# A change to a kernel

A Trainium2 kernel in raw Bass. Each change is traced through the code before it is run; then its result is given, and at the end why.

## The inputs

From the reference program:

~~~python
kernel_name = 'mk_decoder_preln_d1_seqx_r4_f0c10a'
~~~

The reference program's inputs, by name, type and shape:

~~~text
x: float32 [8, 256, 512]
ctx_2048: float32 [8, 256, 512]
mask_BxS2_if1: int32 [8, 256]
L0_attn_w_qkv: float32 [1536, 512]
L0_attn_w_swiglu: float32 [4096, 512]
L0_attn_w_out: float32 [512, 2048]
L0_xattn_w_q: float32 [512, 512]
L0_xattn_w_k: float32 [128, 512]
L0_xattn_w_v: float32 [128, 512]
L0_xattn_w_o: float32 [512, 512]
L0_xattn_b_o: float32 [512]
L0_ffn_gate_w: float32 [8, 512]
L0_ffn_w1: float32 [8, 256, 512]
L0_ffn_w2: float32 [8, 512, 256]
L0_ffn_w3: float32 [8, 256, 512]
L0_ffn_ws1: float32 [256, 512]
L0_ffn_ws2: float32 [512, 256]
L0_ffn_ws3: float32 [256, 512]
~~~

## The kernel

This version passes the check below. Parts that the changes do not touch are left out, as marked.

~~~python
from contextlib import ExitStack
import concourse.bass as bass
from concourse import mybir
from concourse.alu_op_type import AluOpType as ALU
ACT = mybir.ActivationFunctionType
AX = mybir.AxisListType
F32 = mybir.dt.float32
F32R = mybir.dt.float32r
U32 = mybir.dt.uint32
I32 = mybir.dt.int32
P = 128
D = 512
KB = D // P
BATCH, SEQ = 8, 256
TPB = SEQ // P
TILES = BATCH * TPB
DFF = 2048
GROUP = 256
JB = GROUP // P
MLP_GROUPS = DFF // GROUP
EXPERTS = 8
CHUNK = 512
CHUNKS = BATCH * SEQ // CHUNK
TPC = CHUNK // P
PIECE_A = 1024
SLOT = (2 * JB * KB + JB * KB) * P
HEADS, KVG, HD = 32, 8, 16
PAIRS = KVG // 2
PT_PLACES = 6
UNITS = 3 * KVG
LN_EPS = 1e-5
RMS_EPS = 1.1920929e-07
MASKED = -1e37
SLOT_QKV, SLOT_MLP, SLOT_X = 0, 2, 2 + MLP_GROUPS
SLOT_O = SLOT_X + 1
SLOT_MOE = SLOT_X + 2
SLOTS = SLOT_MOE + 1 + EXPERTS
def after(eng, sem, value):
    if not (isinstance(value, int) and value <= 0):
        eng.wait_ge(sem, value)
PIECES = {1: "n10", 2: "kv", 3: "hT0", 4: "k4T0", 5: "n11", 6: "hT1", 7: "k4T1", 8: "q0", 9: "n00",
          10: "oT0", 11: "oT1", 12: "q4T00", 13: "q4T01", 14: "q4T02", 15: "q4T03", 16: "q1", 17: "wo0",
          18: "n01", 19: "wo1", 20: "q4T10", 21: "q4T11", 22: "q4T12", 23: "q4T13"}
def piece_side(name):
    if name[0] == "n":
        return "own" if name[1] == "0" else "out"
    return "out" if name[:2] in ("oT", "wo") else "in"
ORDER = list(PIECES.values())
PIECE_BANKS = 2
IN_BANK = [len(ORDER[k::PIECE_BANKS]) for k in range(PIECE_BANKS)]
def piece_turn(name, b):
    at = ORDER.index(name)
    return at % PIECE_BANKS, IN_BANK[at % PIECE_BANKS] * (b + 1) + at // PIECE_BANKS
def place_a(b_parity, tt):
    return b_parity if tt == 0 else 2
def unit_of(u):
    quad, r = divmod(u, UNITS // 2)
    part, j = divmod(r, 4)
    return 4 * quad + j, range(4) if part == 0 else range(2 * part - 2, 2 * part), int(part > 0)
QUAD_ENDS = (3, 11, 15, 23)
def hold(eng, sem, value, settled):
    eng.wait_ge(sem, value)
    eng.sem_inc(settled, 1)
class Chain:
    def __init__(self, eng, sem, base=0, per=None, settled=None):
        self.eng, self.sem, self.base, self.n, self.per, self.settled = eng, sem, base, 0, per, settled
    def mark(self, ins):
        self.n += 1
        ins.then_inc(self.sem, 1)
        return self.n
    def wait(self, n):
        self.eng.wait_ge(self.sem, self.base + n)
        if self.settled is not None:
            self.eng.sem_inc(self.settled, 1)
    def link(self, ins):
        self.wait(self.mark(ins))
    def done(self):
        assert self.per is None or self.n == self.per, (self.n, self.per)
def decoder_layer(nc: bass.Bass, x, weights, ctx_t, mask, out):
    with ExitStack() as es:
        start = (nc.sbuf_base + 63) // 64 * 64
        place = [start]
        def at(name, shape, dt, off=None):
            size = 4
            for n in shape[1:]:
                size *= n
            if off is None:
                off = place[0]
                place[0] += (size + 31) // 32 * 32
            assert off + size <= nc.sbuf_usable_end, (name, off + size)
            return nc.alloc_sbuf_tensor_at(name, shape, dt, offset=off)
        acc = at("acc", [P, TILES, D], F32)
        feat_at = place[0]
        feat = at("feat", [P, 2, KB, BATCH * SEQ], F32R)
        wsplit = at("wsplit", [P, 2, 2, SLOT], F32R)
        raw0_at = place[0]
        wraw = at("wraw", [P, 2, SLOT], F32)
        raw1_at = raw0_at + 4 * SLOT
        ident = at("ident", [P, P], F32)
        tri = at("tri", [P, 2 * P], F32R)
        causal = at("causal", [P, SEQ], F32)
        half_neg = at("half_neg", [P, 4], F32)
        stats_d = at("stats_d", [P, TPC, 6], F32)
        mv_d = at("mv_d", [P, TPC, 2], F32)
        ln_d = at("ln_d", [P, TPC, 2], F32)
        iota8 = at("iota8", [P, EXPERTS], F32)
        comb = at("comb", [P, TILES, EXPERTS], F32)
        stats = at("stats", [P, TPB, 6], F32)
        mv = at("mv", [P, TPB, 2], F32)
        ln = at("ln", [P, TPB, 8], F32)
        rq = at("rq", [P, 8], F32)
        sums = at("sums", [P, 4], F32)
        temp_at = place[0]
        def region(first):
            place[0] = first
        hTa = at("hTa", [P, 2, 2, KB, P], F32R)
        wv_s = at("wv_s", [P, 3, 2, 2, D], F32R)
        wce = at("wce", [P, 2 * SEQ], F32)
# ... lines 119 to 166 left out
        ps = es.enter_context(nc.psum_tensor("ps", [P, 8, 512], F32))
        names = set()
        def sem(name):
            assert name not in names
            names.add(name)
            return es.enter_context(nc.semaphore(name))
# ... lines 173 to 195 left out
        def slot_block(p, part, at_, n):
            return wsplit[:, p, part, at_:at_ + n]
        @block.sync
        def _(sp):
# ... lines 200 to 225 left out
            sp.wait_ge(c["mask"], BATCH)
            k, n = piece_turn("k4T1", BATCH - 2)
            sp.wait_ge(piece_read[k], n + 1)
            sp.dma_start(wraw[:, 0, :], weights[SLOT_MOE]).then_inc(raw_loaded[0], 16)
            k, n = piece_turn("oT1", BATCH)
            sp.wait_ge(piece_read[k], n + 1)
            sp.dma_start(wraw[:, 1, :], weights[SLOT_MOE + 1]).then_inc(raw_loaded[1], 16)
# ... lines 233 to 245 left out
        def _(pool):
# ... lines 247 to 263 left out
            def split(p, n, base):
                hold(pool, raw_loaded[p], 16 * n, pool_held)
                if not isinstance(n, int) or n >= 1:
                    hold(pool, w_free[p], n, pool_held)
                nc.gpsimd.tensor_copy(wsplit[:, p, 0, :], wraw[:, p, :]).then_inc(split_self, 1)
                hold(pool, split_self, base + 1, pool_held)
                nc.gpsimd.tensor_tensor(out=wsplit[:, p, 1, :], in0=wraw[:, p, :], in1=wsplit[:, p, 0, :],
                                        op=ALU.subtract).then_inc(w_ready[p], 1)
            NORM_OPS, RMS_OPS = 10, 5
            PER_A = NORM_OPS + TPB * RMS_OPS
            def rstd_a(b, ch):
                hold(pool, a["stats"], b + 1, pool_held)
                m, v = mv[:, :, 0:1], mv[:, :, 1:2]
                L = [ln[:, :, i:i + 1] for i in range(8)]
                minus_half = half_neg[:, 0:TPB].rearrange("p (t o) -> p t o", o=1)
                def scaled(out_, in_, mul, add):
                    ch.mark(nc.gpsimd.tensor_scalar(out_, in_, mul, add, ALU.mult, ALU.add))
                def both(out_, in0, in1, op):
                    ch.mark(nc.gpsimd.tensor_tensor(out=out_, in0=in0, in1=in1, op=op))
# ... lines 283 to 300 left out
            def rms(t, i, ch):
                hold(pool, a["ssq"], 2 * t + i + 1, pool_held)
                ch.link(nc.gpsimd.tensor_scalar(rq[:, 2 + i:3 + i], sums[:, i:i + 1], 1.0 / D, RMS_EPS, ALU.mult, ALU.add))
                ch.link(nc.gpsimd.tensor_tensor(out=rq[:, i + 4 * (1 - i):i + 4 * (1 - i) + 1], in0=rq[:, 2 + i:3 + i], in1=half_neg[:, 0:1], op=ALU.pow))
                if i == 0:
                    ch.link(nc.gpsimd.tensor_scalar(rq[:, 0:1], rq[:, 4:5], -1.0, 0.0, ALU.mult, ALU.add))
                pool.sem_inc(a["rms"], 1)
            def batch_a(b, pb, last):
                ch = Chain(pool, a["pool"], b * PER_A + NORM_OPS, None, pool_held)
                for tt in range(TPB):
                    t = 2 * b + tt
                    rms(t, 0, ch)
                    if tt == 0 and not last:
                        rstd_a(b + 1, ch)
                    rms(t, 1, ch)
# ... lines 316 to 336 left out
            PER_C = 4 + 2 + 2
            def ctx_split(b, ch):
                hold(pool, c["ctx"], 16 * b + 16, pool_held)
                if not isinstance(b, int) or b >= 1:
                    hold(pool, c["kv_ps"], b, pool_held)
                ch.link(nc.gpsimd.tensor_copy(ctx_s[:, 0, :, :], ctx_raw[:, :, :]))
                ch.link(nc.gpsimd.tensor_tensor(out=ctx_s[:, 1, :, :], in0=ctx_raw[:, :, :], in1=ctx_s[:, 0, :, :], op=ALU.subtract))
                pool.sem_inc(c["ctx_s"], 1)
            def batch_c(b, last):
                first = isinstance(b, int) and b == 0
                ch = Chain(pool, c["pool"], 2 if first else (b - 1) * PER_C + 2 + (PER_C - 2), PER_C, pool_held)
                hold(pool, c["stats"], b + 1, pool_held)
# ... lines 349 to 354 left out
                for t in range(0 if first else TPB):
# ... lines 356 to 358 left out
                    pool.sem_inc(c["q4"], 1)
                if not last and not first:
                    ch.done()
            pool.wait_ge(mlp[0]["acc"], TPC * CHUNKS * MLP_GROUPS)
# ... lines 363 to 380 left out
        def three(pe, out_, w_hi, w_lo, m_hi, m_lo, first, last):
            nc.tensor.matmul(out_, w_hi, m_hi, start=first, stop=False)
            nc.tensor.matmul(out_, w_lo, m_hi, start=False, stop=False)
            return nc.tensor.matmul(out_, w_hi, m_lo, start=False, stop=last)
        def mlp_pe(pe, s_, groups, slot0, input_ready):
            first_parity = slot0 % 2
            def weights_of(g_par, part):
                return lambda at_, n: slot_block(g_par, part, at_, n)
            def up(s, par, ch, first_of_group, wait_n, static0, between=None):
                if first_of_group:
                    pe.wait_ge(w_ready[par], wait_n)
                for j in range(JB):
                    if not static0:
                        pe.wait_ge(s_["m"], JB * s + j - 1)
                    if input_ready is not None and isinstance(s, int) and s < CHUNKS:
                        pe.wait_ge(*input_ready(s))
                    for kind in range(2):
# ... lines 398 to 402 left out
                    mm.then_inc(s_["up"], 1)
                    if j == 0 and between:
                        between()
            def down(s, par, ch, static0):
# ... lines 407 to 420 left out
        def _(pe):
            pe.wait_ge(consts, 4)
            def transposes(b, tt):
                pe.wait_ge(a["h"], 2 * b + tt + 1)
                for k in range(KB):
                    tr = nc.tensor.transpose(ps[:, 7 * tt, k * P:(k + 1) * P], ha[:, k * P:(k + 1) * P], ident[:, :])
                tr.then_inc(a["hT_ps"], 1)
            def project(b, tt, i):
# ... lines 429 to 433 left out
                for k in range(KB):
                    col = (i * KB + k) * D
                    p, o = col // SLOT, col % SLOT
                    if isinstance(b, int) and t == 0:
                        pe.wait_ge(a["w_piece"], col // PIECE_A + 1)
                    mm = three(pe, ps[:, 1 + i, :], hTa[:, tt, 0, k, :], hTa[:, tt, 1, k, :],
# ... lines 440 to 491 left out
            def run_mlp(s_, groups, slot0, before_up):
                up, down = mlp_pe(pe, s_, groups, slot0, None)
                last_group = groups - 1
                def pair(s, r, g_static, n_expr, parity, last):
                    pass
                par0 = slot0 % 2
                n0 = slot0 // 2
                def steps(s0, count, slot_half, par_first, last, ch0=0):
                    for g in range(count):
                        par = (par_first + g) % 2
                        for ch in range(ch0, CHUNKS):
                            s = s0 + (g * CHUNKS + ch - ch0)
                            final = last and g == count - 1 and ch == CHUNKS - 1
                            if not final:
                                nch = (ch + 1) % CHUNKS
# ... lines 507 to 509 left out
                                up(s + 1, npar, nch, nch == 0, turn + 1, False)
                            down(s, par, ch, isinstance(s, int) and s == 0)
                            if ch == CHUNKS - 1:
                                pe.wait_ge(s_["down"], TPC * s + TPC)
# ... lines 514 to 528 left out
            run_b()
            def piece(name, b, sides):
                k, n = piece_turn(name, b)
                after(pe, piece_read[k], n)
                if piece_side(name) not in sides:
                    pe.sem_inc(piece_read[k], 1)
                    return
                bank = ps[:, 6 + k, :]
                def ready(other):
                    ko, no = piece_turn(other, b)
                    pe.wait_ge(piece_read[ko], no + 1)
                tt = int(name[3] if name[:2] == "q4" or name[:2] == "k4" else name[-1]) if name != "kv" else 0
                if name == "kv":
                    pe.wait_ge(c["ctx_s"], b + 2)
                    for t in range(TPB):
# ... lines 544 to 549 left out
                elif name[:3] == "k4T":
                    tt = int(name[3])
                    ready("kv")
                    for p in range(PAIRS):
                        tr = nc.tensor.transpose(bank[:, p * P:(p + 1) * P], k4[:, tt, 2 * p:2 * p + 2, :, :].rearrange("t g r d -> t (g r d)"),
# ... lines 555 to 559 left out
                        tr = nc.tensor.transpose(bank[:, kb * P:(kb + 1) * P], hc[:, kb * P:(kb + 1) * P], ident[:, :])
                    tr.then_inc(c["hT_ps"], 1)
                elif name[:3] == "q4T":
                    tt, r = int(name[3]), int(name[4])
                    pe.wait_ge(c["q4"], 2 * (b + 1) + tt + 1)
                    for i in range(4):
                        n = 4 * r + i
                        tr = nc.tensor.transpose(bank[:, i * P:(i + 1) * P], q4[:, 2 * n:2 * n + 2, :, :].rearrange("t h r d -> t (h r d)"),
                                                 ident[:, :])
                    tr.then_inc(c["q4T_ps"], 1)
                elif name[:1] == "q":
                    ready(f"hT{tt}")
                    for kb in range(KB):
                        mm = three(pe, bank, hTc[:, tt, 0, kb, :], hTc[:, tt, 1, kb, :],
                                   slot_block(0, 0, kb * D, D), slot_block(0, 1, kb * D, D), kb == 0, kb == KB - 1)
                    mm.then_inc(c["q_ps"], 1)
                elif name[0] == "n":
                    n = 4 * (b - int(name[1])) + 2 * int(name[1]) + tt
                    pe.wait_ge(c["o_raw"], n + 1)
                    for i in range(4):
                        tr = nc.tensor.transpose(bank[:, i * P:(i + 1) * P], o_raw[:, tt, i * P:(i + 1) * P], ident[:, :])
                    tr.then_inc(c["n_ps"], 1)
                elif name[:2] == "oT":
                    ready("n11")
                    for kb in range(KB):
                        tr = nc.tensor.transpose(bank[:, kb * P:(kb + 1) * P], o_tok[par(b, 1)][:, tt, kb * P:(kb + 1) * P], ident[:, :])
                    tr.then_inc(c["oT_ps"], 1)
                else:
                    ready(f"oT{tt}")
                    bo = KB * (D + EXPERTS)
                    nc.tensor.matmul(bank, tri[0:1, P:2 * P], wsplit[0:1, 1, 0, bo:bo + D], start=True, stop=False)
                    nc.tensor.matmul(bank, tri[0:1, P:2 * P], wsplit[0:1, 1, 1, bo:bo + D], start=False, stop=False)
                    for kb in range(KB):
                        mm = three(pe, bank, oT[:, tt, 0, kb, :], oT[:, tt, 1, kb, :],
                                   slot_block(1, 0, kb * D, D), slot_block(1, 1, kb * D, D), False, kb == KB - 1)
                    mm.then_inc(c["wo_ps"], 1)
            parity_now = [0]
            def par(b, back):
                return (parity_now[0] + back) % 2
            def scores(b, u):
                v, heads, tile = unit_of(u)
                after(pe, c["mx"], UNITS * b + u - 1)
                rows = slice(64 * (v % 2), 64 * (v % 2) + 64)
                w = P * (tile + 1)
                for n, i in enumerate(heads):
                    mm = nc.tensor.matmul(ps[:, u % 2, n * w:(n + 1) * w], q4T[rows, par(b, 0), 4 * (v // 2) + i, tile * P:(tile + 1) * P],
                                          k4T[rows, par(b, 0), v // 2, 0:w], start=True, stop=True)
                mm.then_inc(c["S"], 1)
            def probs_t(b, u):
                pe.wait_ge(c["P"], UNITS * b + u + 1)
                after(pe, c["PT"], UNITS * b + u - 1)
                for i in range(4):
                    tr = nc.tensor.transpose(ps[:, 2 + u % 2, i * P:(i + 1) * P], sc[:, u % 4, i * P:(i + 1) * P], ident[:, :])
                tr.then_inc(c["PT_ps"], 1)
            def attend(b, u, back):
                pe.wait_ge(c["PT"], UNITS * b + u + 4)
                if u % 12 in (0, 4):
                    ends = sum(u > e for e in QUAD_ENDS)
                    after(pe, c["o_raw"], 4 * b + ends - 1)
                _, heads, tile = unit_of(u)
                for m in range(tile + 1):
                    for j in range(4):
                        v = unit_of(u + j)[0]
                        p_in = pt[:, (u + j) % PT_PLACES, :].rearrange("p (n m t) -> p m n t", m=tile + 1, t=P)
                        mm = nc.tensor.matmul(ps[32 * j:32 * j + 32, 4 + tile, heads[0] * P:(heads[-1] + 1) * P],
                                              v32[:, par(b, back), m, v, :], p_in[:, m, :, :], start=(m == 0), stop=(m == tile))
                mm.then_inc(c["O"], 1)
            def pass_c(b, sides, units=UNITS):
                first = isinstance(b, int) and b == 0
                for u in range(UNITS):
                    if units:
                        for name in {0: ["q4T02", "q4T03"], 4: ["q4T12", "q4T13"]}.get(u, []):
                            k, n = piece_turn(name, b - 1)
                            pe.wait_ge(piece_read[k], n + 1)
                        scores(b, u)
                    if units or u < 3:
                        if u >= 2 or not first:
                            if units or u < 2:
                                probs_t(b, u - 2)
                        if u == 2 and not first:
                            attend(b - 1, UNITS - 4, 1)
                        if u >= 6 and u % 4 == 2:
                            attend(b, u - 6, 0)
                    if u in PIECES:
                        piece(PIECES[u], b, sides)
            pe.wait_ge(w_ready[0], SLOT_X // 2 + 1)
            pe.wait_ge(mlp[0]["acc"], TPC * CHUNKS * MLP_GROUPS)
            for name in ORDER:
                parity_now[0] = 1
                piece(name, -1, ("in",))
            parity_now[0] = 0
            pass_c(0, ("in", "own"))
            pe.wait_ge(w_ready[1], SLOT_X // 2 + 1)
            with pe.Fori(0, BATCH // 2 - 1) as i:
                for half in range(2):
                    parity_now[0] = (1 + half) % 2
                    pass_c(2 * i + (1 + half), ("in", "own", "out"))
            pe.sem_inc(w_free[0], 1)
            parity_now[0] = (BATCH - 1) % 2
            pass_c(BATCH - 1, ("own", "out"))
            parity_now[0] = BATCH % 2
            pass_c(BATCH, ("out",), 0)
            def hT_d(cc):
                if cc:
                    pe.wait_ge(d["copied"], cc)
                after(pe, mlp[1]["acc"], TPC * (cc - 2))
                for t in range(TPC):
                    pe.wait_ge(d["h"], TPC * cc + t + 1)
                    for k in range(KB):
                        tr = nc.tensor.transpose(ps[:, 4 + t, k * P:(k + 1) * P], hd[:, t, k * P:(k + 1) * P], ident[:, :])
                    tr.then_inc(d["hT_ps"], 1)
            def logits(cc):
                pe.wait_ge(d["hT"], TPC * (cc + 1))
                for k in range(KB):
                    for part in range(2):
                        mm = nc.tensor.matmul(ps[0:2 * EXPERTS, 7, :], router_w[:, k, :, :].rearrange("p a e -> p (a e)"),
                                              feat[:, part, k, cc * CHUNK:(cc + 1) * CHUNK], start=(k + part == 0), stop=(k + part == KB))
                mm.then_inc(d["logit"], 1)
            def logits_t(cc):
                pe.wait_ge(d["logits_f"], cc + 1)
                after(pe, mlp[1]["acc"], TPC * (cc - 2) + 1)
                for t in range(TPC):
                    tr = nc.tensor.transpose(ps[:, 4, t * 2 * EXPERTS:(t + 1) * 2 * EXPERTS], logits_f[:, t * P:(t + 1) * P],
                                             ident[0:2 * EXPERTS, 0:2 * EXPERTS])
                tr.then_inc(d["logit_ps"], 1)
            k, n = piece_turn("wo1", BATCH)
            pe.wait_ge(piece_read[k], n + 1)
            pe.wait_ge(d["router"], 1)
            pe.sem_inc(w_free[1], 1)
            s_ = mlp[1]
            up, down, steps = run_mlp(s_, 1 + EXPERTS, SLOT_MOE, lambda s, ch: None)
            hT_d(0)
            logits(0)
            logits_t(0)
            for cc in range(CHUNKS):
                more = cc + 1 < CHUNKS
                up(cc, 0, cc, cc == 0, SLOT_MOE // 2 + 1, cc == 0, (lambda: hT_d(cc + 1)) if more else None)
                if more:
                    logits(cc + 1)
                if cc:
                    pe.wait_ge(d["logits_f"], min(cc + 2, CHUNKS))
                    pe.wait_ge(d["copied"], min(cc + 1, CHUNKS))
                    down(cc - 1, 0, cc - 1, cc == 1)
                if more:
                    logits_t(cc + 1)
            steps(CHUNKS - 1, 1, SLOT_MOE // 2, 0, False, CHUNKS - 1)
            with pe.Fori(0, EXPERTS // 2 - 1) as i:
                steps(i * (2 * CHUNKS) + CHUNKS, 2, i + SLOT_MOE // 2, 1, False)
            i = EXPERTS // 2 - 1
            steps(i * 2 * CHUNKS + CHUNKS, 2, i + SLOT_MOE // 2, 1, True)
        def mlp_act(act, s_):
            def act_step(s, ch, static0, js=range(JB)):
                for j in js:
                    act.wait_ge(s_["up"], JB * s + j + 1)
                    nc.scalar.activation(sg[:, j, :], ps[:, 2 * j + 1, :], ACT.Silu).then_inc(s_["silu"], 1)
                    act.wait_ge(s_["m"], JB * s + j + 1)
                    if not (isinstance(s, int) and s < 2):
                        act.wait_ge(s_["down"], TPC * s - TPC)
                    nc.scalar.copy(m_s[:, ch % 2, 0, j, :], m_f[:, j, :]).then_inc(s_["hi"], 1)
            return act_step
        @block.scalar
        def _(act):
            def hT_hi(b, tt):
                t = 2 * b + tt
                act.wait_ge(a["hT_ps"], t + 1)
                after(act, a["v"], t - 1)
                nc.scalar.copy(hTa[:, tt, 0, :, :], ps[:, 7 * tt, :]).then_inc(a["hT_hi"], 1)
            def squares(b, pb, tt, i, out_):
                t = 2 * b + tt
                act.wait_ge(a[("q", "k")[i]], t + 1)
                nc.scalar.activation(out_, ps[:, 1 + i, :], ACT.Square, accum_out=sums[:, i:i + 1]).then_inc(a["ssq"], 1)
            def exp_q(b, pb, tt):
                t = 2 * b + tt
                after(act, a["scan"], 2 * b - 2 if tt == 0 else 2 * b)
                squares(b, pb, tt, 0, e_q[:, place_a(pb, tt), :])
                act.wait_ge(a["rms"], 2 * t + 1)
                nc.scalar.activation(e_q[:, place_a(pb, tt), :], ps[:, 1, :], ACT.Exp, scale=rq[:, 0:1]).then_inc(a["e"], 1)
            def exp_k(b, pb, tt, between=None):
                t = 2 * b + tt
                after(act, a["split"], t)
                squares(b, pb, tt, 1, w_k[:, :])
                if between:
                    between()
                act.wait_ge(a["rms"], 2 * t + 2)
                nc.scalar.activation(w_k[:, :], ps[:, 2, :], ACT.Exp, scale=rq[:, 1:2]).then_inc(a["w"], 1)
                act.wait_ge(a["w"], t + 1)
                nc.scalar.activation(wv_s[:, place_a(pb, tt), 0, 0, :], w_k[:, :], ACT.Copy).then_inc(a["w_hi"], 1)
            def wv_hi(b, pb, tt):
                act.wait_ge(a["wv"], 2 * b + tt + 1)
                nc.scalar.copy(wv_s[:, place_a(pb, tt), 1, 0, :], wv_f[:, :]).then_inc(a["wv_hi"], 1)
            def w_cum(b, half):
                s = 2 * b + half
                act.wait_ge(a["w_sum"], s + 1)
                after(act, a["den"], s)
                nc.scalar.activation(wce[:, :], ps[:, 5, :], ACT.Copy, bias=1e-6).then_inc(a["wce"], 1)
            def y_hi(b, half):
                act.wait_ge(a["y"], 2 * b + half + 1)
                cols = slice(b * SEQ, (b + 1) * SEQ) if isinstance(b, int) else bass.ds(b * SEQ, SEQ)
                nc.scalar.copy(feat[:, 0, 2 * half:2 * half + 2, cols], den[:, :].rearrange("p (k n) -> p k n", k=2)).then_inc(a["yhi"], 1)
            def batch_a(b, pb, first, last):
                exp_q(b, pb, 0)
                hT_hi(b, 1)
                exp_k(b, pb, 0, None if first else lambda: w_cum(b - 1, 0))
                if not first:
                    y_hi(b - 1, 0)
                wv_hi(b, pb, 0)
                if not last:
                    hT_hi(b + 1, 0)
                exp_q(b, pb, 1)
                if not first:
                    w_cum(b - 1, 1)
                exp_k(b, pb, 1)
                if not first:
                    y_hi(b - 1, 1)
                wv_hi(b, pb, 1)
            for n in range(2 * SLOT // PIECE_A):
                s, at_ = divmod(n * PIECE_A, SLOT)
                if n == 2:
                    hT_hi(0, 0)
                act.wait_ge(piece_loaded[n], 16)
                nc.scalar.copy(wsplit[:, s, 0, at_:at_ + PIECE_A], qkv_raw[:, n * PIECE_A:(n + 1) * PIECE_A]).then_inc(a["w_hi_piece"], 1)
            batch_a(0, 0, True, False)
            with act.Fori(0, BATCH // 2 - 1) as i:
                for r in range(2):
                    batch_a(2 * i + (1 + r), (1 + r) % 2, False, False)
            batch_a(BATCH - 1, (BATCH - 1) % 2, False, True)
            act.wait_ge(raw_loaded[0], 16)
            act.wait_ge(w_free[0], 1)
            nc.scalar.copy(wsplit[:, 0, 0, :], wraw[:, 0, :]).then_inc(a["w2_hi"], 1)
            for half in range(2):
                w_cum(BATCH - 1, half)
                y_hi(BATCH - 1, half)
            act.wait_ge(a["yT"], 2 * BATCH)
            step = mlp_act(act, mlp[0])
            for s in range(2 * CHUNKS):
                step(s, s % CHUNKS, s == 0)
            with act.Fori(1, MLP_GROUPS // 2) as i:
                for r in range(2 * CHUNKS):
                    step(i * (2 * CHUNKS) + r, r % CHUNKS, False)
            def piece(name, b, pb):
                k, n = piece_turn(name, b)
                bank = ps[:, 6 + k, :]
                if name[:3] == "k4T":
                    t = int(name[3])
                    act.wait_ge(c["k4T_ps"], 2 * (b + 1) + t + 1)
                    nc.scalar.copy(k4T[:, pb, :, t * P:(t + 1) * P], bank.rearrange("p (k n) -> p k n", k=PAIRS)).then_inc(piece_read[k], 1)
                elif name[:3] == "q4T":
                    t, r = int(name[3]), int(name[4])
                    act.wait_ge(c["q4T_ps"], 8 * (b + 1) + 4 * t + r + 1)
                    nc.scalar.copy(q4T[:, pb, 4 * r:4 * r + 4, t * P:(t + 1) * P], bank.rearrange("p (k n) -> p k n", k=4)).then_inc(piece_read[k], 1)
            def exps(b, u):
                _, heads, tile = unit_of(u)
                act.wait_ge(c["mx"], UNITS * b + u + 1)
                w = P * (tile + 1)
                for n in range(len(heads)):
                    cols = sc[:, u % 4, n * w:(n + 1) * w]
                    ins = nc.scalar.activation(cols, cols, ACT.Exp, bias=mxs[:, u % 4, n:n + 1], scale=-1.0)
                ins.then_inc(c["P"], 1)
            def pt_read(b, u):
                act.wait_ge(c["PT_ps"], UNITS * b + u + 1)
                after(act, c["O"], UNITS // 4 * b + (u - PT_PLACES) // 4 + 1)
                nc.scalar.copy(pt[:, u % PT_PLACES, :], ps[:, 2 + u % 2, :]).then_inc(c["PT"], 1)
            def copy_out(b, end):
                n = QUAD_ENDS.index(end)
                act.wait_ge(c["O"], UNITS // 4 * b + (end + 1) // 4)
                after(act, c["n_ps"], 4 * b + n - 1)
                nc.scalar.copy(o_raw[:, n % 2, :], ps[:, 4 + n % 2, :]).then_inc(c["o_raw"], 1)
            def pass_c(b, pb, sides, units=UNITS):
                first = isinstance(b, int) and b == 0
                for u in range(UNITS):
                    if (units or u < 2) and (u >= 2 or not first):
                        pt_read(b, u - 2)
                    if units:
                        exps(b, u)
                    if units and u - 4 in QUAD_ENDS:
                        copy_out(b, u - 4)
                    if u == 3 and not first:
                        copy_out(b - 1, UNITS - 1)
                    if u - 1 in PIECES and piece_side(PIECES[u - 1]) in sides:
                        piece(PIECES[u - 1], b, pb)
                if piece_side(PIECES[UNITS - 1]) in sides:
                    piece(PIECES[UNITS - 1], b, pb)
            act.wait_ge(raw_loaded[1], 16 * (SLOT_O // 2))
            act.wait_ge(w_free[1], SLOT_O // 2)
            nc.scalar.copy(wsplit[:, 1, 0, :], wraw[:, 1, :]).then_inc(c["wo_hi"], 1)
            act.wait_ge(mlp[0]["acc"], TPC * CHUNKS * MLP_GROUPS)
            for name in ORDER:
                if piece_side(name) == "in":
                    piece(name, -1, 0)
            act.wait_ge(w_ready[1], SLOT_X // 2 + 1)
            pass_c(0, 1, ("in", "own"))
            with act.Fori(0, BATCH // 2 - 1) as i:
                for half in range(2):
                    pass_c(2 * i + (1 + half), half, ("in", "own", "out"))
            pass_c(BATCH - 1, 0, ("own", "out"))
            pass_c(BATCH, 1, ("out",), 0)
            def hT_hi_d(cc):
                for t in range(TPC):
                    g = TPC * cc + t
                    act.wait_ge(d["hT_ps"], g + 1)
                    nc.scalar.copy(feat[:, 0, :, g * P:(g + 1) * P], ps[:, 4 + t, :].rearrange("p (k n) -> p k n", k=KB)).then_inc(d["hT_hi"], 1)
            def logits_out(cc):
                act.wait_ge(d["logit"], cc + 1)
                after(act, d["logit_ps"], cc)
                nc.scalar.copy(logits_f[:, :], ps[0:2 * EXPERTS, 7, :]).then_inc(d["logits_f"], 1)
            def exps_d(cc):
                act.wait_ge(d["shifted"], cc + 1)
                nc.scalar.activation(gl[:, 2, :, :], gl[:, 1, :, :], ACT.Exp).then_inc(d["ex"], 1)
            k, n = piece_turn("wo1", BATCH)
            act.wait_ge(piece_read[k], n + 1)
            step = mlp_act(act, mlp[1])
            hT_hi_d(0)
            logits_out(0)
            exps_d(0)
            for cc in range(CHUNKS):
                more = cc + 1 < CHUNKS
                step(cc, cc, cc == 0, [0])
                if more:
                    hT_hi_d(cc + 1)
                step(cc, cc, cc == 0, [1])
                if more:
                    logits_out(cc + 1)
                    exps_d(cc + 1)
            with act.Fori(0, EXPERTS // 2) as i:
                for r in range(2 * CHUNKS):
                    step(i * (2 * CHUNKS) + (CHUNKS + r), r % CHUNKS, False)
        def mlp_dve(dve, s_, scale_of):
            def hidden(s, j, ch):
                dve.wait_ge(s_["silu"], JB * s + j + 1)
                nc.vector.tensor_tensor(m_f[:, j, :], ps[:, 2 * j, :], sg[:, j, :], ALU.mult).then_inc(s_["m"], 1)
            def low(s, j, ch):
                dve.wait_ge(s_["hi"], JB * s + j + 1)
                nc.vector.tensor_tensor(m_s[:, ch % 2, 1, j, :], m_f[:, j, :], m_s[:, ch % 2, 0, j, :], ALU.subtract).then_inc(s_["lo"], 1)
            def sums_(s, t, tile, scale):
                dve.wait_ge(s_["down"], TPC * s + t + 1)
                if scale is None:
                    nc.vector.tensor_tensor(acc[:, tile, :], ps[:, 4 + t, :], acc[:, tile, :], ALU.add).then_inc(s_["acc"], 1)
                else:
                    nc.vector.scalar_tensor_tensor(out=acc[:, tile, :], in0=ps[:, 4 + t, :], scalar=scale, in1=acc[:, tile, :],
                                                   op0=ALU.mult, op1=ALU.add).then_inc(s_["acc"], 1)
            def head(s, ch, js=range(JB)):
                for j in js:
                    hidden(s, j, ch)
                    low(s, j, ch)
            def steps(s0, groups, last, expert, ch0=0):
                for g in range(groups):
                    for ch in range(ch0, CHUNKS):
                        s = s0 + (g * CHUNKS + ch - ch0)
                        if not (last and g == groups - 1 and ch == CHUNKS - 1):
                            head(s + 1, (ch + 1) % CHUNKS)
                        if not (isinstance(s, int) and s < CHUNKS):
                            dve.wait_ge(s_["acc"], TPC * s + TPC - TPC * CHUNKS)
                        for t in range(TPC):
                            tile = ch * TPC + t
                            scale = None
                            if expert is not None:
                                e = expert + g
# ... lines 917 to 920 left out
        def _(dve):
            def accs(b, tt):
                return acc[:, 2 * b + tt, :] if isinstance(b, int) else acc[:, bass.ds(2 * b + tt, 1), :].rearrange("p o d -> p (o d)")
            def norm_stats(b, s_, ch):
                for t in range(TPB):
                    ch.mark(nc.vector.bn_stats(stats[:, t, :], accs(b, t)))
                hold(dve, ch.sem, ch.base + ch.n, dve_held)
                for t in range(TPB):
                    ins = nc.vector.bn_aggr(mv[:, t, :], stats[:, t, :])
                    ch.mark(ins)
                ch.wait(ch.n)
                dve.sem_inc(s_, 1)
            def h_a(b, tt):
                after(dve, a["hT_ps"], 2 * b + tt)
                dve.wait_ge(a["rstd"], b + 1)
                nc.vector.tensor_scalar(ha[:, :], accs(b, tt), mv[:, tt, 0:1], ln[:, tt, 1:2], ALU.subtract, ALU.mult).then_inc(a["h"], 1)
            def residual_a(b):
                dve.wait_ge(a["h"], 2 * b + TPB)
                for tt in range(TPB):
                    nc.vector.tensor_scalar(accs(b, tt), accs(b, tt), ln[:, tt, 2:3], ln[:, tt, 3:4], ALU.mult, ALU.add).then_inc(a["acc"], 1)
            def hT_lo(b, tt):
                dve.wait_ge(a["hT_hi"], 2 * b + tt + 1)
                hi, lo = (hTa[:, tt, part, :, :].rearrange("p k n -> p (k n)") for part in range(2))
                nc.vector.tensor_tensor(lo, ps[:, 7 * tt, :], hi, ALU.subtract).then_inc(a["hT"], 1)
            def w_times_v(b, tt):
                t = 2 * b + tt
                dve.wait_ge(a["v"], t + 1)
                dve.wait_ge(a["w"], t + 1)
                after(dve, a["split"], t)
                nc.vector.tensor_tensor(wv_f[:, :], ps[:, 3, :], w_k[:, :], ALU.mult).then_inc(a["wv"], 1)
            def y_a(b, half):
                s = 2 * b + half
                dve.wait_ge(a["scan"], s + 1)
                dve.wait_ge(a["wce"], s + 1)
                after(dve, a["yT"], s)
                nc.vector.scalar_tensor_tensor(out=den[:, :], in0=ps[:, 6, :], scalar=1.0, in1=wce[:, :], op0=ALU.add,
                                               op1=ALU.mult).then_inc(a["den"], 1)
                dve.wait_ge(a["den"], s + 1)
                nc.vector.reciprocal(den[:, :], den[:, :]).then_inc(a["rec"], 1)
                dve.wait_ge(a["rec"], s + 1)
                nc.vector.tensor_tensor(den[:, :], ps[:, 4, :], den[:, :], ALU.mult).then_inc(a["y"], 1)
            def y_lo(b, half):
                dve.wait_ge(a["yhi"], 2 * b + half + 1)
                cols = slice(b * SEQ, (b + 1) * SEQ) if isinstance(b, int) else bass.ds(b * SEQ, SEQ)
                nc.vector.tensor_tensor(feat[:, 1, 2 * half:2 * half + 2, cols], den[:, :].rearrange("p (k n) -> p k n", k=2),
                                        feat[:, 0, 2 * half:2 * half + 2, cols], ALU.subtract).then_inc(a["yT"], 1)
# ... lines 967 to 1024 left out
            def masks(b, pb):
                dve.wait_ge(c["mask_i"], 16 * b + 16)
                nc.vector.tensor_scalar(pad[:, :], msk_i[:, :], 0.0, MASKED, ALU.is_equal, ALU.mult).then_inc(c["pad"], 1)
                dve.wait_ge(c["pad"], b + 1)
                nc.vector.tensor_tensor(msk[:, pb, 0, :], pad[:, 0:P], causal[:, P:SEQ], ALU.add)
                nc.vector.tensor_tensor(msk[:, pb, 1:3, :].rearrange("p a n -> p (a n)"), pad[:, :],
                                        causal[:, :], ALU.add).then_inc(c["mask"], 1)
            def norm_c(b, t):
                nc.vector.bn_stats(stats[:, t, :], accs(b, t)).then_inc(c["dve"], 1)
                hold(dve, c["dve"], 4 * b + 2 * t + 1, dve_held)
                nc.vector.bn_aggr(mv[:, t, :], stats[:, t, :]).then_inc(c["dve"], 1)
                dve.wait_ge(c["dve"], 4 * b + 2 * t + 2)
                if t == TPB - 1:
                    dve.sem_inc(c["stats"], 1)
            def h_c(b, t):
                dve.wait_ge(c["rstd"], b + 1)
                after(dve, c["hT_ps"], 2 * b + t)
                nc.vector.tensor_scalar(hc[:, :], accs(b, t), mv[:, t, 0:1], ln[:, t, 0:1], ALU.subtract, ALU.mult).then_inc(c["h"], 1)
            def piece(name, b, pb):
                k, n = piece_turn(name, b)
                bank = ps[:, 6 + k, :]
                if name == "kv":
                    dve.wait_ge(c["kv_ps"], b + 2)
                    kv_in = bank.rearrange("p (t n) -> p t n", t=TPB)
                    for t in range(TPB):
                        k_in = kv_in[:, t, 0:P].rearrange("p (g o d) -> p g o d", g=KVG, o=1).broadcast_to([P, KVG, 2, HD])
                        ins = nc.vector.tensor_copy(k4[:, t, :, 0:2, :].bitcast(F32R), k_in)
                    ins.then_inc(c["kv_hi"], 1)
                    after(dve, c["O"], UNITS // 4 * b)
                    for t in range(TPB):
                        nc.vector.tensor_copy(v32[:, 1 - pb, t, :, 0:HD], kv_in[:, t, P:SEQ].rearrange("p (g d) -> p g d", g=KVG))
                    dve.wait_ge(c["kv_hi"], b + 2)
                    for t in range(TPB):
                        k_in = kv_in[:, t, 0:P].rearrange("p (g o d) -> p g o d", g=KVG, o=1).broadcast_to([P, KVG, 2, HD])
                        ins = nc.vector.tensor_tensor(k4[:, t, :, 2:4, :].bitcast(F32R), k_in, k4[:, t, :, 0:2, :], ALU.subtract)
                    ins.then_inc(piece_read[k], 1)
                elif name[:2] in ("hT", "oT"):
                    t = int(name[2])
                    tile, which, i = (hTc, "hT", b + 1) if name[0] == "h" else (oT, "oT", b - 1)
                    hi, lo = (tile[:, t, part, :, :].rearrange("p k n -> p (k n)") for part in range(2))
                    dve.wait_ge(c[which + "_ps"], 2 * i + t + 1)
                    nc.vector.tensor_copy(hi, bank).then_inc(c[which + "_hi"], 1)
                    dve.wait_ge(c[which + "_hi"], 2 * i + t + 1)
                    nc.vector.tensor_tensor(lo, bank, hi, ALU.subtract).then_inc(piece_read[k], 1)
                elif name in ("q0", "q1"):
                    t = int(name[1])
                    dve.wait_ge(c["q_ps"], 2 * (b + 1) + t + 1)
                    after(dve, c["q4T_ps"], 8 * (b + 1) + 4 * t)
                    q_in = bank.rearrange("p (h d) -> p h d", h=HEADS)
                    nc.vector.tensor_copy(q4[:, :, 0, :].bitcast(F32R), q_in).then_inc(c["q_hi"], 1)
                    dve.wait_ge(c["q_hi"], 2 * (b + 1) + t + 1)
                    nc.vector.tensor_tensor(q4[:, :, 1, :].bitcast(F32R), q_in, q4[:, :, 0, :], ALU.subtract).then_inc(piece_read[k], 1)
                    if isinstance(b, int) and b == -1:
                        dve.wait_ge(piece_read[k], n + 1)
                        nc.vector.tensor_copy(q4[:, :, 2:4, :], q4[:, :, 0:2, :]).then_inc(c["q4"], 1)
                elif name[0] == "n":
                    quad, t = int(name[1]), int(name[2])
                    n = 4 * (b - quad) + 2 * quad + t
                    dve.wait_ge(c["n_ps"], n + 1)
                    o32 = bank.rearrange("p (i j d) -> p i j d", i=4, j=4)
                    r = rden[:, :].rearrange("p (i j o) -> p i j o", i=4, j=4)
                    nc.vector.reciprocal(r, o32[:, :, :, HD:HD + 1]).then_inc(c["rden"], 1)
                    dve.wait_ge(c["rden"], n + 1)
                    dst = o_tok[(pb + quad) % 2][:, t, quad * SEQ:(quad + 1) * SEQ].rearrange("p (j i d) -> p i j d", i=4, j=4)
                    nc.vector.tensor_tensor(dst, o32[:, :, :, 0:HD], r.broadcast_to([P, 4, 4, HD]), ALU.mult).then_inc(piece_read[k], 1)
                elif name[:2] == "wo":
                    t = int(name[2])
                    dve.wait_ge(c["wo_ps"], 2 * (b - 1) + t + 1)
                    nc.vector.tensor_tensor(accs(b - 1, t), bank, accs(b - 1, t), ALU.add).then_inc(piece_read[k], 1)
            def maxes(b, u, pb):
                _, heads, tile = unit_of(u)
                hold(dve, c["S"], UNITS * b + u + 1, dve_held)
                if not (isinstance(b, int) and b == 0 and u < 4):
                    hold(dve, c["PT_ps"], UNITS * b + u - 3, dve_held)
                w = P * (tile + 1)
                m_in = msk[:, pb, 0, :] if tile == 0 else msk[:, pb, 1:3, :].rearrange("p a n -> p (a n)")
                for n in range(len(heads)):
                    ins = nc.vector.tensor_tensor_reduce(sc[:, u % 4, n * w:(n + 1) * w], ps[:, u % 2, n * w:(n + 1) * w], m_in, -0.25, 3e38,
                                                         ALU.add, ALU.min, mxs[:, u % 4, n:n + 1])
                ins.then_inc(c["mx"], 1)
            def pass_c(b, pb, sides, units=UNITS):
                first = isinstance(b, int) and b == 0
                for u in range(UNITS):
                    if "in" in sides:
                        if u < TPB:
                            norm_c(b + 1, u)
                        if u == 9:
                            masks(b + 1, 1 - pb)
                        if u == 2:
                            h_c(b + 1, 0)
                        if u == 4:
                            h_c(b + 1, 1)
                    if units:
                        maxes(b, u, pb)
                    if u - 1 in PIECES and piece_side(PIECES[u - 1]) in sides:
                        piece(PIECES[u - 1], b, pb)
            norm_c(0, 0)
            norm_c(0, 1)
            masks(0, 0)
            dve.wait_ge(c["wo_hi"], 1)
            nc.vector.tensor_tensor(wsplit[:, 1, 1, :], wraw[:, 1, :], wsplit[:, 1, 0, :], ALU.subtract).then_inc(w_ready[1], 1)
            for name in ORDER:
                if piece_side(name) == "in":
                    if name == "kv":
                        h_c(0, 0)
                    if name == "k4T0":
                        h_c(0, 1)
                    piece(name, -1, 1)
            dve.wait_ge(w_ready[1], SLOT_X // 2 + 1)
            pass_c(0, 0, ("in", "own"))
            with dve.Fori(0, BATCH // 2 - 1) as i:
                for half in range(2):
                    pass_c(2 * i + (1 + half), (1 + half) % 2, ("in", "own", "out"))
            pass_c(BATCH - 1, 1, ("own", "out"))
            pass_c(BATCH, 0, ("out",), 0)
            k, n = piece_turn("wo1", BATCH)
            dve.wait_ge(piece_read[k], n + 1)
            dve.wait_ge(d["iota"], 1)
            chd = Chain(dve, d["dve"])
            def stats_chunk(cc):
                for t in range(TPC):
                    chd.mark(nc.vector.bn_stats(stats_d[:, t, :], acc[:, TPC * cc + t, :]))
                chd.wait(chd.n)
                for t in range(TPC):
                    chd.mark(nc.vector.bn_aggr(mv_d[:, t, :], stats_d[:, t, :]))
                chd.wait(chd.n)
                dve.sem_inc(d["stats"], 1)
            def h_d(cc):
                dve.wait_ge(d["rstd"], cc + 1)
                after(dve, d["hT_ps"], TPC * cc)
                for t in range(TPC):
                    nc.vector.tensor_scalar(hd[:, t, :], acc[:, TPC * cc + t, :], mv_d[:, t, 0:1], ln_d[:, t, 1:2], ALU.subtract,
                                            ALU.mult).then_inc(d["h"], 1)
            def hT_lo_d(cc):
                for t in range(TPC):
                    g = TPC * cc + t
                    dve.wait_ge(d["hT_hi"], g + 1)
                    cols = slice(g * P, (g + 1) * P)
                    nc.vector.tensor_tensor(feat[:, 1, :, cols], ps[:, 4 + t, :].rearrange("p (k n) -> p k n", k=KB), feat[:, 0, :, cols],
                                            ALU.subtract).then_inc(d["hT"], 1)
            def router(cc):
                dve.wait_ge(d["logit_ps"], cc + 1)
                by_part = ps[:, 4, 0:TPC * 2 * EXPERTS].rearrange("p (t a e) -> p t a e", t=TPC, a=2)
                chd.link(nc.vector.tensor_copy(gl[:, 0, :, :], by_part[:, :, 0, :]))
                chd.link(nc.vector.tensor_tensor(gl[:, 0, :, :], by_part[:, :, 1, :], gl[:, 0, :, :], ALU.add))
                dve.sem_inc(d["copied"], 1)
                chd.link(nc.vector.tensor_reduce(gs[:, 0, :], gl[:, 0, :, :], AX.X, ALU.max))
                def per_tile(x):
                    return x.rearrange("p (t o) -> p t o", o=1).broadcast_to([P, TPC, EXPERTS])
                nc.vector.tensor_tensor(gl[:, 1, :, :], gl[:, 0, :, :], per_tile(gs[:, 0, :]), ALU.subtract).then_inc(d["shifted"], 1)
                dve.wait_ge(d["ex"], cc + 1)
                chd.link(nc.vector.tensor_reduce(gs[:, 1, :], gl[:, 2, :, :], AX.X, ALU.add))
                chd.link(nc.vector.reciprocal(gs[:, 2, :], gs[:, 1, :]))
                chd.link(nc.vector.tensor_tensor(gl[:, 3, :, :], gl[:, 2, :, :], per_tile(gs[:, 2, :]), ALU.mult))
                for t in range(TPC):
                    chd.mark(nc.vector.max(gl[:, 4, t, :], gl[:, 3, t, :]))
                chd.wait(chd.n)
                for t in range(TPC):
                    chd.mark(nc.vector.max_index(gi[:, t, :], gl[:, 4, t, :], gl[:, 3, t, :]))
                chd.wait(chd.n)
                chd.link(nc.vector.tensor_copy(gl[:, 5, :, :], gi[:, :, :]))
                iota = iota8[:, :].rearrange("p (o e) -> p o e", o=1).broadcast_to([P, TPC, EXPERTS])
                for j in range(2):
                    chd.mark(nc.vector.tensor_tensor(gl[:, 6 + j, :, :], iota, gl[:, 5, :, j:j + 1].broadcast_to([P, TPC, EXPERTS]), ALU.is_equal))
                chd.wait(chd.n)
                for j in range(2):
                    chd.mark(nc.vector.tensor_tensor(gl[:, 6 + j, :, :], gl[:, 6 + j, :, :],
                                                     gl[:, 4, :, j:j + 1].broadcast_to([P, TPC, EXPERTS]), ALU.mult))
                chd.wait(chd.n)
                chd.link(nc.vector.tensor_tensor(comb[:, TPC * cc:TPC * cc + TPC, :], gl[:, 6, :, :], gl[:, 7, :, :], ALU.add))
            head, steps = mlp_dve(dve, mlp[1], comb)
# ... lines 1196 to 1225 left out
def blocks(w_t):
    k, n = w_t.shape
    return w_t.reshape(k // P, P, n).transpose(1, 0, 2).reshape(P, k // P * n)
def group_slot(up, gate, down):
    import numpy as np
    cols = []
    for w in (up, gate):
        t = w.T.reshape(KB, P, JB, P)
        cols.append(t.transpose(1, 2, 0, 3).reshape(P, JB * KB * P))
    cols.append(blocks(down.T))
    return np.concatenate(cols, axis=1)
def kernel(**inputs):
# ... lines 1238 to 1249 left out
    rows = np.concatenate([np.arange(h * HD, (h + 1) * HD) for h in order])
    kv = np.concatenate([f["L0_xattn_w_k"], f["L0_xattn_w_v"]])
    slots.append(np.concatenate([blocks(f["L0_xattn_w_q"][rows].T), blocks(kv.T)], axis=1))
    o_slot = np.zeros((P, SLOT), np.float32)
    o_slot[:, :KB * D] = blocks(f["L0_xattn_w_o"].T)
# ... lines 1255 to 1267 left out
    args = [nc.dram_tensor(n, v.shape, mybir.dt.from_np(v.dtype), kind="ExternalInput").ap() for n, v in arrays.items()]
    out = nc.dram_tensor("out", (BATCH * SEQ, D), F32, kind="ExternalOutput").ap()
# ... lines 1270 to 1273 left out
~~~

## The check

Each version is built for the chip and then run in the instruction-level simulator with its race detector on. The run must end, and the outputs must be finite and agree with the reference within bounds. A version can fail by a data race, a semaphore race, a deadlock, NaN or inf, wrong values, a read of memory that it has not written, or a refusal by the build. The simulator fills memory that was never written with NaN and refuses most reads of bytes that still belong to an earlier tile.

## Change 1, to the kernel above

~~~diff
--- before.py
+++ after.py
@@ -38,9 +38,7 @@
 def after(eng, sem, value):
     if not (isinstance(value, int) and value <= 0):
         eng.wait_ge(sem, value)
-PIECES = {1: "n10", 2: "kv", 3: "hT0", 4: "k4T0", 5: "n11", 6: "hT1", 7: "k4T1", 8: "q0", 9: "n00",
-          10: "oT0", 11: "oT1", 12: "q4T00", 13: "q4T01", 14: "q4T02", 15: "q4T03", 16: "q1", 17: "wo0",
-          18: "n01", 19: "wo1", 20: "q4T10", 21: "q4T11", 22: "q4T12", 23: "q4T13"}
+PIECES = {1: "n10", 2: "hT0", 3: "kv", 4: "n11", 5: "hT1", 6: "k4T0", 7: "k4T1", 8: "q0", 9: "oT0", 10: "n00", 11: "oT1", 12: "wo0", 13: "q4T00", 14: "q4T01", 15: "q4T02", 16: "q4T03", 17: "q1", 18: "n01", 19: "wo1", 20: "q4T10", 21: "q4T11", 22: "q4T12", 23: "q4T13"}
 def piece_side(name):
     if name[0] == "n":
         return "own" if name[1] == "0" else "out"
~~~

### Trace

1. The diff has one hunk. The dictionary `PIECES` is reordered, which changes `ORDER`, the bank and turn from `piece_turn` (PSUM banks 6 and 7, semaphores `piece_read[0]` and `piece_read[1]`), and the slot `u` at which `pass_c` runs each piece on PE, ACT and DVE. The moves are hT0 3→2, kv 2→3, n11 5→4, hT1 6→5, k4T0 4→6, oT0 10→9, n00 9→10, wo0 17→12, q4T00..03 to 13..16, and q1 16→17. No buffer or shape changes.

2. Set of names and turns. There are still 23 names, none lost or doubled. `IN_BANK` is [12, 11] as before. Index 0 n10 takes bank 6, index 1 hT0 bank 7, 2 kv bank 6, 3 n11 bank 7, 4 hT1 bank 6, 5 k4T0 bank 7, and 22 q4T13 bank 6. For b=-1, hT0 gets k=1, n=11*0+0=0, so `after` emits nothing. kv gets n=1, met by the PE `sem_inc` for the skipped n10. For b=0, hT0 waits for 11, the full bank-7 count of the previous round. All engines derive the turn from the same function, so the numbering is consistent.

3. Dependencies by `ready`. k4T0 (6) and k4T1 (7) follow kv (3). q0 (8) follows hT0, and q1 (17) follows hT1. oT0 (9) and oT1 (11) call `ready("n11")`, which is at 4. wo0 (12) follows oT0 and wo1 (19) follows oT1. Every producer comes earlier in the list. n00 at 10 needs `o_raw >= 4b+1`; ACT `copy_out(b, 3)` runs at u=7, and PE `attend(b, 0)` at u=6, so that wait is met.

4. Steady slots for hT. Does the earlier hT0 still find `hc` written? In DVE `pass_c`, `if u == 2: h_c(b + 1, 0)` precedes `piece(PIECES[u - 1])`, which handles hT0 at u=3. `h_c(b+1, 1)` comes at u=4 and hT1 is handled at u=6. The DVE order h_c, hT0, h_c, hT1 therefore survives in the loop. `h_c(b+1,1)` needs `hT_ps >= 2(b+1)+1`, given by PE at u=2.

5. The prologue does not use those slots. DVE runs:
`for name in ORDER: if piece_side(name) == "in": if name == "kv": h_c(0, 0)`, then `if name == "k4T0": h_c(0, 1)`, then `piece(name, -1, 1)`.
Are those two anchors still ahead of the hT pieces? The old "in" order was kv, hT0, k4T0, hT1, so h_c(0,0) preceded hT0 and h_c(0,1) preceded hT1. The new order is hT0, kv, hT1, k4T0. First trip: name is hT0, neither `if` applies, and `piece("hT0", -1, 1)` is issued with i=0 and t=0. It executes `dve.wait_ge(c["hT_ps"], 1)`. The `h_c(0, 0)` that writes `hc` and increments `c["h"]` is issued only on the next trip, after that wait.

6. Who raises `c["hT_ps"]` to 1? PE does: in its own prologue n10 is skipped and hT0 is the first real piece. Its transposes read `hc[:, kb * P:(kb + 1) * P]` and end in `tr.then_inc(c["hT_ps"], 1)`. The line just before them, where `c["h"]` would be waited for, lies in the left-out 555 to 559. `c["h"]` is incremented by `h_c`, and the matching places in the other phases wait: `pe.wait_ge(a["h"], 2 * b + tt + 1)` and `pe.wait_ge(d["h"], TPC * cc + t + 1)`. With the same wait here, PE needs `c["h"] >= 1` from DVE while DVE needs `hT_ps >= 1` from PE. Neither value can come from elsewhere in the printed code. Without it, PE would read `hc` before any write by `h_c`.

7. Could another engine release the cycle? ACT's prologue handles only k4T and q4T, and waits on `c["k4T_ps"]`, which PE issues after kv. Pool computes the reciprocal deviation and `ctx_s`; none of its printed lines touches `c["hT_ps"]`. The DVE wait is a blocking instruction on the queue that holds h_c(0,0), so no scheduling helps. hT1 has the same fault one step later: its wait for 2 precedes h_c(0,1), which sits at k4T0.

8. Remaining places, briefly. The `sp` wait on k4T1 of round BATCH-2 keeps the last kv and ctx use ahead of the `wraw[:, 0]` reload as far as the printed lines show, since k4T1 is still after kv. `k4` is overwritten by kv at the next round, after ACT-side k4T reads of the previous one are long past. Pool's order between `ctx_split` and q4 work is in left-out lines 349 to 358. None of this is reached.

9. Weighing: the prologue cycle between DVE and PE over `hT_ps` and `h` is met first and on every schedule. The only residual doubt is the unseen PE wait, whose absence would let PE read `hc` before any write by `h_c`. The forecast is a deadlock before the first cross-attention pass.

Verdict before the run: it deadlocks (chance of passing: 2 in 100).

### Result

The version deadlocked.

~~~text
DeadlockException: Deadlock detected!
simulate(): machine quiescent with 34 timeline(s) still parked — deadlock:
  core 0 I-10505: parked on SemWait { wait: SyncWait { sync_type: semaphore, id: 161, ant_name: Some("c_hT_ps"), wait_mode: sem_ge_imm, wait_value: Some(1), wait_reg: None }, receive_overhead_ns: 7 }
  core 0 I-156: parked on SemWait { wait: SyncWait { sync_type: semaphore, id: 152, ant_name: Some("c_ctx_s"), wait_mode: sem_ge_imm, wait_value: Some(2), wait_reg: None }, receive_overhead_ns: 0 }
  core 0 I-3600: parked on SemWait { wait: SyncWait { sync_type: semaphore, id: 160, ant_name: Some("c_h"), wait_mode: sem_ge_imm, wait_value: Some(1), wait_reg: None }, receive_overhead_ns: 29 }
[cut]
~~~

## Trying a fix

Step 5 found this. The message's `c_hT_ps` wait for 1 is the DVE line in `piece("hT0", -1, 1)`; the `c_h` wait for 1 is likely the left-out PE wait before the transposes. A repair has to issue both `h_c` calls before their own hT pieces, as step 7 implies for hT1.

~~~diff
--- before.py
+++ after.py
@@ -1124,7 +1124,7 @@
             for name in ORDER:
                 if piece_side(name) == "in":
-                    if name == "kv":
+                    if name == "hT0":
                         h_c(0, 0)
-                    if name == "k4T0":
+                    if name == "hT1":
                         h_c(0, 1)
                     piece(name, -1, 1)
~~~

DVE now raises `c["h"]` to 1 before its wait on hT0. `h_c(0, 1)` follows hT0, so its wait for `hT_ps` at 1 can be met. The new order in the loop stays: every printed bank turn finds its predecessor served in an earlier slot. The risk is Pool: were `ctx_split` to precede the rstd work in the left-out lines, kv behind hT0 would close another cycle. The leading wait on `c["stats"]` makes that unlikely. Chance of passing: 88 in 100.

The patched version passed the check.

The run confirms that moving the two anchors ends the deadlock, with the new order of `PIECES` kept; the patched version was not run on a chip. The patch cures the fault, adds no wait and gives up nothing of the change. The hT1 anchor was not tested alone. The PE wait and Pool's order lie in left-out lines and were inferred, not read; of Pool's order this run bears out only that it closes no cycle.

## Why change 1 failed

The deciding rule is that an engine works through its own instruction stream in order and passes no wait before it is met, so an `h_c` written behind a wait cannot help to meet it. Before the change, kv stood before hT0 and k4T0 before hT1, and that order alone put each `h_c` ahead of its piece. The Trainium skill's page on debugging hangs lists unsatisfiable semaphore waits as a cause of hangs, so a chip would hang too (not run).

The trace in hindsight. Step 5 decided it, and the cause is the real one. Step 6 rested on left-out lines 555 to 559 for PE's wait; the message's wait on `c_h` bears out that such a wait exists.

Step 8 is loose in "after ACT-side k4T reads of the previous one": `k4` itself is read by PE's transposes, while ACT copies the PSUM bank into `k4T`. The order it claims still holds, since ACT's copy comes after those transposes.

The second fault named in step 7, hT1 waiting for 2 before `h_c(0, 1)`, is real by the code but was not reached in the failing run. The patched version lacks it, since its second anchor is hT1. The recounted turns (12 and 11 per bank) and slots agree.

To carry over. When an order table is changed, check each loop that walks it for side work tied to a particular name, such as `h_c` at "kv" and "k4T0". Confirm for the prologue separately from the steady loop that this work is still issued before the piece that depends on it.
